# A change to a kernel

A Trainium2 kernel in Tile. Each change is traced through the code before it is run; then its result is given, and at the end why.

## The inputs

From the reference program:

~~~python
kernel_name = 'mk_xattn_seq_d4_seqx_r4_88f8f2'
~~~

The reference program's inputs, by name, type and shape:

~~~text
x: float32 [32, 128, 1024]
ctx_4096: float32 [32, 128, 1024]
mask_Bx1x4096_ff1: float32 [32, 1, 1024]
L0_xattn_W_in: float32 [384, 128]
L0_xattn_b_in: float32 [384]
L0_xattn_W_out: float32 [128, 128]
L0_xattn_b_out: float32 [128]
L1_xattn_Wq: float32 [1024, 1024]
L1_xattn_Aq: float32 [1024, 16]
L1_xattn_Bq: float32 [16, 1024]
L1_xattn_Wk: float32 [1024, 256]
L1_xattn_Ak: float32 [1024, 16]
L1_xattn_Bk: float32 [16, 256]
L1_xattn_Wv: float32 [1024, 256]
L1_xattn_Av: float32 [1024, 16]
L1_xattn_Bv: float32 [16, 256]
L1_xattn_Wo: float32 [1024, 1024]
L1_xattn_Ao: float32 [1024, 16]
L1_xattn_Bo: float32 [16, 1024]
L2_xattn_W_in: float32 [384, 128]
L2_xattn_b_in: float32 [384]
L2_xattn_W_out: float32 [128, 128]
L2_xattn_b_out: float32 [128]
L3_xattn_W1: float32 [6, 6]
L3_xattn_g1: float32 [6]
L3_xattn_b1: float32 [6]
L3_xattn_W2: float32 [3, 6]
L3_xattn_g2: float32 [3]
L3_xattn_b2: float32 [3]
L3_xattn_W3: float32 [1, 3]
L3_xattn_g3: float32 [1]
L3_xattn_b3: float32 [1]
~~~

## The kernel

This version passes the check below.

~~~python
import math
from contextlib import ExitStack
import concourse.bass as bass
import concourse.tile as tile
from concourse import mybir
from concourse.masks import make_identity
from concourse._compat import with_exitstack
F32 = mybir.dt.float32
U32 = mybir.dt.uint32
BF16 = mybir.dt.bfloat16
F16 = mybir.dt.float16
AF = mybir.ActivationFunctionType
ALU = mybir.AluOpType
AX = mybir.AxisListType
PSUM = bass.MemoryType.PSUM
DRAM = bass.MemoryType.DRAM
P = 128
B, C, T = 32, 128, 1024
NT = T // P
NH0, CH = 8, 64
DH0 = C // NH0
NCH = T // CH
NEG = -1000000000.0
EPS = 1e-05
NH1, NKV, HD = 32, 8, 32
KV = NKV * HD
R = 16
LORA = 2.0
KN = 30
KR = 32
TINY = 1e-20
LOWEST = -3.4028234663852886e38
CT = 2 * NT
NCK = B * NT // CT
CW = CT * KN
HALF_PI = math.pi / 2.0
def bcast(ap, axis, n):
    v = ap.unsqueeze(axis)
    shape = list(v.shape)
    shape[axis] = n
    return v.to_broadcast(shape)
@with_exitstack
def stacked_xattn_kernel(ctx: ExitStack, tc: tile.TileContext, io: dict, out: bass.AP):
    nc = tc.nc
    V, S, PE = nc.vector, nc.scalar, nc.tensor
    const = ctx.enter_context(tc.tile_pool(name="const", bufs=1))
    dram1 = ctx.enter_context(tc.tile_pool(name="dram1", bufs=1, space=DRAM))
    ident = const.tile([P, P], F32, name="ident")
    make_identity(nc, ident)
    eps_t = const.tile([P, 1], F32, name="eps_t")
    V.memset(eps_t, EPS)
    def small(name, n):
        t = const.tile([P, n], F32, name=name)
        nc.sync.dma_start(t, io[name].partition_broadcast(P))
        return t
    W1, g1, b1 = small("W1", 36), small("g1", 6), small("b1", 6)
    W2, g2, b2 = small("W2", 18), small("g2", 3), small("b2", 3)
    W3, g3, b3 = small("W3", 3), small("g3", 1), small("b3", 1)
    u1 = const.tile([P, 6, 3], F32, name="u1")
    ub = const.tile([P, 6], F32, name="ub")
    W1v = W1.rearrange("p (j i) -> p j i", i=6)
    V.tensor_reduce(ub, W1v[:, :, 3:6], AX.X, ALU.add)
    V.tensor_scalar(ub, ub, 1.0 / 3.0, None, ALU.mult)
    V.tensor_tensor(u1, W1v[:, :, 0:3], W1v[:, :, 3:6], ALU.add)
    V.tensor_tensor(u1, u1, bcast(ub, 2, 3), ALU.subtract)
    st1 = const.tile([P, 6, NCK, 6], F32, name="st1")
    NG = P // 4
    hl_d = dram1.tile([P, B, 2, NT * NG], BF16, name="hl_d")
    hi_d = dram1.tile([B * NT, KR, P], BF16, name="hi_d")
    co_d = dram1.tile([P, NCK, CW * 3], F32, name="co_d")
    att_d = dram1.tile([P, B * NT * KR], F32, name="att_d")
    x3_d = dram1.tile([P, B * NT * C], F32, name="x3_d")
    NKB, SW = T // P, 256
    w1_d = {n: dram1.tile([T // SW, P, NKB * SW], F32, name=f"w1_{n}") for n in "qo"}
    sa = ExitStack()
    l3 = sa.enter_context(tc.tile_pool(name="l3", bufs=1))
    kw = sa.enter_context(tc.tile_pool(name="kw", bufs=2))
    kq = sa.enter_context(tc.tile_pool(name="kq", bufs=1))
    w1p = sa.enter_context(tc.tile_pool(name="w1p", bufs=1))
    wts = sa.enter_context(tc.tile_pool(name="wts", bufs=1))
    wst = sa.enter_context(tc.tile_pool(name="wst", bufs=3))
    ins = sa.enter_context(tc.tile_pool(name="ins", bufs=1))
    act = sa.enter_context(tc.tile_pool(name="act", bufs=4))
    wk = sa.enter_context(tc.tile_pool(name="wk", bufs=1))
    tn = sa.enter_context(tc.tile_pool(name="tn", bufs=2))
    pd_ps = sa.enter_context(tc.tile_pool(name="pd_ps", bufs=2, space=PSUM))
    g_ps = sa.enter_context(tc.tile_pool(name="g_ps", bufs=1, space=PSUM))
    mm_ps = sa.enter_context(tc.tile_pool(name="mm_ps", bufs=2, space=PSUM))
    sc_ps = sa.enter_context(tc.tile_pool(name="sc_ps", bufs=2, space=PSUM))
    tr_ps = sa.enter_context(tc.tile_pool(name="tr_ps", bufs=1, space=PSUM))
    neg_one = l3.tile([P, 1], F32, name="neg_one")
    V.memset(neg_one, -1.0)
    ident16 = l3.tile([P, P], BF16, name="ident16")
    V.tensor_copy(ident16, ident)
    ones16 = l3.tile([P, P], BF16, name="ones16")
    V.memset(ones16, 1.0)
    xes = [l3.tile([P, NT, P], BF16, name=f"xe{i}") for i in range(2)]
    for xe in xes:
        V.memset(xe, 0.0)
    of_tile = l3.tile([3 * NT, NT], BF16, name="of_tile")
    with nc.allow_low_precision("0 and 1"):
        V.tensor_reduce(
            of_tile, ident[0 : 3 * NT, 0 : 3 * NT].rearrange("p (t i) -> p t i", i=3), AX.X, ALU.add
        )
    quad = l3.tile([P, 1], F32, name="quad")
    for q in range(4):
        V.memset(quad[32 * q : 32 * q + 32, :], 8.0 * q)
    cent = l3.tile([P, B * NT, 3], F32, name="cent")
    nc.sync.dma_start(cent, io["pts"].rearrange("(t p) i -> p t i", p=P))
    ctab = l3.tile([P, B, 3, 3, NT], BF16, name="ctab")
    rest = act.tile([P, B, 3, NT], F32, name="rest", tag="a4")
    V.tensor_copy(rest, cent.rearrange("p (b l) i -> p b i l", l=NT))
    for i in range(3):
        V.tensor_copy(ctab[:, :, :, i, :], rest)
        if i < 2:
            V.tensor_tensor(rest, rest, ctab[:, :, :, i, :], ALU.subtract)
    iota_p = l3.tile([P, 1], F32, name="iota_p")
    nc.gpsimd.iota(iota_p, pattern=[[0, 1]], base=0, channel_multiplier=1, allow_small_or_imprecise_dtypes=True)
    iota_l = l3.tile([P, NT, KN], BF16, name="iota_l")
    nc.gpsimd.iota(
        iota_l, pattern=[[1, NT], [0, KN]], base=0, channel_multiplier=0, allow_small_or_imprecise_dtypes=True
    )
    def work(tag):
        return w1p.tile([P, CW], F32, name=tag, tag=tag)
    def norms(b):
        p = ins.tile([P, T], F32, name="cx", bufs=2)
        nc.sync.dma_start(p, io["ctx"][b])
        sq = kq.tile([P, T], F32, name="sq")
        S.activation(sq, p, AF.Square)
        xx_ps = g_ps.tile([P, NT], F32, name="xx_ps", tag="g")
        for t in range(NT):
            PE.matmul(xx_ps[:, t : t + 1], sq[:, t * P : t * P + P], neg_one, start=True, stop=True)
        nxx = kw.tile([P, NT], F32, name="nxx")
        S.copy(nxx, xx_ps)
        rx = kq.tile([P, NT], F32, name="rx")
        S.activation(rx, xx_ps, AF.Copy, scale=0.5)
        xp = kq.tile([P, NT, 3], BF16, name="xp")
        for i in range(3):
            nc.gpsimd.tensor_copy(xp[:, :, i], rx)
            if i < 2:
                nc.gpsimd.tensor_tensor(rx, rx, xp[:, :, i], ALU.subtract)
        xt_ps = g_ps.tile([3 * NT, P], BF16, name="xt_ps", tag="g")
        PE.transpose(xt_ps, xp.rearrange("p t i -> p (t i)"), ident16)
        xr = kq.tile([3 * NT, P], BF16, name="xr")
        S.copy(xr, xt_ps)
        xe = xes[b % 2]
        nc.gpsimd.tensor_tensor(xe[0 : 3 * NT], bcast(xr, 1, NT), bcast(of_tile, 2, P), ALU.mult)
        return p, nxx, xe
    def topk(b, p, nxx, xe):
        idx = kw.tile([P, NT, KR], U32, name="idx")
        for t in range(NT):
            v = kw.tile([P, T], F32, name="v")
            for h in range(2):
                s = slice(512 * h, 512 * h + 512)
                pd = pd_ps.tile([P, 512], F32, name="pd")
                PE.matmul(pd, p[:, t * P : t * P + P], p[:, s], start=True, stop=False)
                PE.matmul(
                    pd, ones16, xe[:, 4 * h : 4 * h + 4, :].rearrange("p t n -> p (t n)"), start=False, stop=True
                )
                S.activation(v[:, s], pd, AF.Identity, bias=nxx[:, t : t + 1], scale=2.0)
            top = kw.tile([P, 8], F32, name="top")
            for r in range(KR // 8):
                ix = idx[:, t, 8 * r : 8 * r + 8]
                V.max(top, v)
                V.max_index(ix, top, v)
                if r < KR // 8 - 1:
                    V.match_replace(v, top, v, LOWEST)
            if t < NT - 1:
                yield
        n = slice(b * NT, (b + 1) * NT)
        ixt = kq.tile([P, NT, NG], U32, name="ixt")
        V.transpose(ixt.rearrange("p t g -> p (t g)"), idx.rearrange("p t k -> p (t k)"))
        u = kq.tile([P, NT, NG], U32, name="u")
        V.tensor_scalar(u, ixt, P - 1, None, ALU.bitwise_and)
        hl = kw.tile([P, 2, NT, NG], BF16, name="hl")
        V.tensor_copy(hl[:, 0], u)
        for q in range(4):
            h = slice(q * NG, q * NG + NG)
            nc.sync.dma_start(hi_d[n, :, h].rearrange("t k g -> k t g"), hl[h, 0])
        V.tensor_scalar(u, ixt, 7, None, ALU.logical_shift_right)
        V.tensor_scalar(hl[:, 1], u, quad, None, ALU.add)
        nc.sync.dma_start(hl_d[:, b], hl.rearrange("p e t g -> p e (t g)"))
        V.tensor_scalar(idx, idx, 7, None, ALU.logical_shift_right)
        lof = kw.tile([P, NT, KR], BF16, name="lof")
        V.tensor_copy(lof, idx)
        lofs[b] = lof
        yield
    lofs, cos = {}, {}
    def gather(b):
        H = KN // 2
        if b % 2 == 0:
            cos[b // 2] = kw.tile([P, CW, 3], F32, name="co")
        co = cos[b // 2]
        lof = lofs.pop(b)
        for t in range(NT):
            el = kw.tile([P, NT, KN], BF16, name="el")
            V.tensor_tensor(el, iota_l, bcast(lof[:, t, 0:KN], 1, NT), ALU.is_equal)
            for h in range(2):
                ks = slice(h * H, (h + 1) * H)
                oh = kw.tile([P, H, P], BF16, name="oh")
                nc.sync.dma_start(
                    oh.rearrange("p k n -> p (k n)"),
                    hi_d[b * NT + t, ks, :].rearrange("k n -> (k n)").partition_broadcast(P),
                )
                V.tensor_scalar(oh, oh, iota_p, None, ALU.is_equal)
                sel = kw.tile([P, H, 9, NT], F32, name="sel")
                for k0 in range(0, H, 5):
                    gps = g_ps.tile([P, 5, 9 * NT], F32, name="gps", tag="g")
                    for k in range(5):
                        PE.matmul(
                            gps[:, k, :],
                            oh[:, k0 + k, :],
                            ctab[:, b].rearrange("p i e l -> p (i e l)"),
                            start=True,
                            stop=True,
                        )
                    S.copy(sel[:, k0 : k0 + 5].rearrange("p k i l -> p k (i l)"), gps)
                a = sel.rearrange("p k (i e) l -> p (k i) e l", e=3)
                a0 = a[:, :, 0, :]
                G = nc.gpsimd
                G.tensor_tensor(a0, a0, a[:, :, 1, :], ALU.add)
                G.tensor_tensor(a0, a0, a[:, :, 2, :], ALU.add)
                a3 = a0.rearrange("p (k i) l -> p k i l", i=3)
                G.tensor_tensor(a3, a3, bcast(el[:, :, ks].rearrange("p l k -> p k l"), 2, 3), ALU.mult)
                G.tensor_tensor(a0[:, :, 0:4], a0[:, :, 0:4], a0[:, :, 4:8], ALU.add)
                G.tensor_tensor(a0[:, :, 0:2], a0[:, :, 0:2], a0[:, :, 2:4], ALU.add)
                c0 = ((b % 2) * NT + t) * KN + h * H
                G.tensor_tensor(
                    co[:, c0 : c0 + H, :].rearrange("p k i -> p (k i)"), a0[:, :, 0], a0[:, :, 1], ALU.add
                )
            yield
    def atan2(dst, y, x, signed_x):
        ay, q, t = work("ay"), work("q"), work("t")
        S.activation(ay, y, AF.Abs)
        if signed_x:
            ax = work("ax")
            S.activation(ax, x, AF.Abs)
        else:
            ax = x
        V.tensor_tensor(q, ax, ay, ALU.max)
        V.reciprocal(q, q)
        V.tensor_tensor(t, ax, ay, ALU.min)
        V.tensor_tensor(q, q, t, ALU.mult)
        S.activation(q, q, AF.Arctan)
        V.tensor_tensor(t, ay, ax, ALU.is_gt)
        V.tensor_scalar(t, t, -2.0, None, ALU.mult)
        V.scalar_tensor_tensor(q, t, 1.0, q, ALU.add, ALU.mult)
        V.scalar_tensor_tensor(q, t, -HALF_PI / 2.0, q, ALU.mult, ALU.add)
        if signed_x:
            V.tensor_scalar(t, x, 0.0, -2.0, ALU.is_lt, ALU.mult)
            V.scalar_tensor_tensor(q, t, 1.0, q, ALU.add, ALU.mult)
            V.scalar_tensor_tensor(q, t, -HALF_PI, q, ALU.mult, ALU.add)
        V.tensor_scalar(t, y, 0.0, -2.0, ALU.is_lt, ALU.mult)
        V.scalar_tensor_tensor(dst, t, 1.0, q, ALU.add, ALU.mult)
    def sph(c):
        cc = cos.pop(c)
        rel = []
        for i in range(3):
            d = work(f"r{i}")
            nc.gpsimd.tensor_tensor(
                d.rearrange("p (t k) -> p t k", k=KN),
                cc[:, :, i].rearrange("p (t k) -> p t k", k=KN),
                bcast(cent[:, c * CT : c * CT + CT, i], 2, KN),
                ALU.subtract,
            )
            rel.append(d)
        xr, yr, zr = rel
        s2, r2, w = work("s2"), work("rr"), work("w")
        S.activation(s2, xr, AF.Square)
        S.activation(w, yr, AF.Square)
        V.tensor_tensor(s2, s2, w, ALU.add)
        S.activation(w, zr, AF.Square)
        V.tensor_tensor(r2, s2, w, ALU.add)
        sxy = work("sxy")
        V.tensor_scalar(sxy, s2, TINY, None, ALU.max)
        S.activation(sxy, sxy, AF.Sqrt)
        V.tensor_scalar(w, r2, TINY, None, ALU.max)
        S.activation(cc[:, :, 0], w, AF.Sqrt)
        for y, x, q2 in ((zr, sxy, r2), (yr, xr, s2)):
            V.scalar_tensor_tensor(y, q2, TINY, y, ALU.is_ge, ALU.mult)
            V.scalar_tensor_tensor(x, q2, TINY, x, ALU.is_ge, ALU.mult)
            V.scalar_tensor_tensor(x, q2, TINY, x, ALU.is_lt, ALU.add)
        atan2(cc[:, :, 1], zr, sxy, False)
        atan2(cc[:, :, 2], yr, xr, True)
        for i in range(3):
            V.bn_stats(st1[:, i, c, :], cc[:, :, i])
            h = work(f"r{i}")
            nc.gpsimd.tensor_tensor(h, cc[:, :, (i + 1) % 3], cc[:, :, (i + 2) % 3], ALU.add)
            V.bn_stats(st1[:, 3 + i, c, :], h)
        nc.sync.dma_start(co_d[:, c], cc.rearrange("p n i -> p (n i)"))
    m_half = wts.tile([P, 1], F32, name="m_half")
    V.memset(m_half, -0.5)
    pm = wts.tile([P, 2], F32, name="pm")
    V.tensor_reduce(pm, ident.rearrange("p (g h d) -> p h g d", h=2, d=DH0), AX.XY, ALU.add)
    half = wts.tile([P, P], BF16, name="half")
    V.memset(half, 0.0)
    mkey = wts.tile([P, NCH // 2, CH], BF16, name="mkey")
    V.memset(mkey, 0.0)
    parts, left = [], NEG * math.sqrt(DH0)
    for i in range(3):
        m, e = math.frexp(left)
        parts.append(math.ldexp(float(int(m * 256)), e - 8))
        left -= parts[i]
    assert left == 0.0
    for d in range(2):
        hb = act.tile([P, 3, P], BF16, name=f"hb{d}", tag="a4")
        V.memset(hb, 0.0)
        for i in range(3):
            V.memset(hb[:, i, d * CH : d * CH + CH], parts[i])
            nc.sync.dma_start(half[3 * d + i : 3 * d + i + 1, :], hb[0:1, i, :])
    lw = {}
    for L in (0, 2):
        wi = wts.tile([P, 3 * C], F32, name=f"wi{L}")
        nc.sync.dma_start(wi, io[f"WiT{L}"])
        wo = wts.tile([P, C], F32, name=f"wo{L}")
        nc.sync.dma_start(wo, io[f"WoT{L}"])
        bi = wts.tile([P, 3], F32, name=f"bi{L}")
        nc.sync.dma_start(bi, io[f"bi{L}"])
        bk = wts.tile([P, 2], F32, name=f"bk{L}")
        V.tensor_scalar(bk, pm, bi[:, 1:2], None, ALU.mult)
        bo = wts.tile([P, 1], F32, name=f"bo{L}")
        nc.sync.dma_start(bo, io[f"bo{L}"])
        lw[L] = (wi, wo, bi, bk, bo)
    wkk = wts.tile([P, NKB, KV], F32, name="wkk")
    wv = wts.tile([P, NKB, KV], F32, name="wv")
    for nm, n in (("q", T), ("k", KV), ("v", KV), ("o", T)):
        at = act.tile([R, T], F32, name=f"at_{nm}", tag="a4")
        nc.sync.dma_start(at, io[f"A{nm}T"])
        bt = act.tile([R, n], F32, name=f"bt_{nm}", tag="a4")
        nc.sync.dma_start(bt, io[f"B{nm}"])
        for j in range(n // SW):
            c0 = j * SW
            w = {"k": wkk, "v": wv}.get(nm)
            if w is None:
                w = wst.tile([P, NKB, SW], F32, name="w1")
            nc.sync.dma_start(w, io[f"W{nm}"].rearrange("(k p) n -> p k n", p=P)[:, :, c0 : c0 + SW])
            for kb in range(NKB):
                ps = mm_ps.tile([P, SW], F32, name="lora_ps", tag="mm")
                PE.matmul(ps, at[:, kb * P : kb * P + P], bt[:, c0 : c0 + SW], start=True, stop=True)
                V.scalar_tensor_tensor(w[:, kb, :], ps, LORA, w[:, kb, :], ALU.mult, ALU.add)
            if nm in "qo":
                nc.sync.dma_start(w1_d[nm][j], w.rearrange("p k n -> p (k n)"))
    def w1_slice(nm, j):
        w = wst.tile([P, NKB, SW], F32, name="w1")
        nc.sync.dma_start(w.rearrange("p k n -> p (k n)"), w1_d[nm][j])
        return w
    vb = wts.tile([P, NCH, NH0 // 2, 2 * DH0 + 2], F32, name="vb")
    V.memset(vb, 0.0)
    for h in range(2):
        V.memset(vb[h * CH : h * CH + CH, :, :, 2 * DH0 + h : 2 * DH0 + h + 1], 1.0)
    vt = wts.tile([P, NKV, HD + 1], F32, name="vt")
    V.memset(vt, 1.0)
    def transposed(s4):
        ps = tr_ps.tile([P, 4, P], F32, name="tr", tag="tr")
        for j in range(4):
            PE.transpose(ps[:, j, :], s4[:, j * P : j * P + P], ident)
        return ps
    def weights_of(sps, nh, scale):
        n = sps.shape[2]
        mx = tn.tile([P, nh], F32, name="mx", tag=f"mx{nh}")
        V.tensor_reduce(mx, sps, AX.X, ALU.max)
        s = wk.tile([P, nh, n], F32, name="s", tag="s", bufs=2)
        V.tensor_tensor(s, sps, bcast(mx, 2, n), ALU.subtract)
        S.activation(s, s, AF.Exp, scale=scale)
        pt = wk.tile([P, 4, P], F32, name="pt", tag="pt", bufs=2)
        S.copy(pt, transposed(s.rearrange("p h k -> p (h k)")))
        return pt
    def chunk_attention(L, cx, mrow, mkey, xin):
        wi, wo, bi, bk, bo = lw[L]
        q = act.tile([P, T], F32, name="q", tag="a4")
        k = wk.tile([P, 2, T], F32, name="k")
        for h in range(2):
            s = slice(512 * h, 512 * h + 512)
            ps = mm_ps.tile([P, 512], F32, name="q_ps", tag="mm")
            PE.matmul(ps, wi[:, 0:C], cx[:, s], start=True, stop=True)
            S.activation(q[:, s], ps, AF.Identity, bias=bi[:, 0:1])
            ps = mm_ps.tile([P, 512], F32, name="k_ps", tag="mm")
            PE.matmul(ps, wi[:, C : 2 * C], cx[:, s], start=True, stop=True)
            for e in range(2):
                S.activation(k[:, e, s], ps, AF.Identity, bias=bk[:, e : e + 1], scale=pm[:, e : e + 1])
        yield
        wvh = wi[:, 2 * C : 3 * C].rearrange("p (g h d) -> p h g d", h=2, d=DH0)
        for g in range(2):
            ps = mm_ps.tile([P, NCH // 2, NH0 // 2, DH0], F32, name="v_ps", tag="mm")
            for j in range(NCH // 2):
                c0 = (g * (NCH // 2) + j) * CH
                for e in range(2):
                    PE.matmul(
                        ps[e * CH : e * CH + CH, j, :, :], cx[:, c0 : c0 + CH], wvh[:, e], start=True, stop=True
                    )
            for e in range(2):
                h = slice(e * CH, e * CH + CH)
                S.copy(vb[h, g * (NCH // 2) : (g + 1) * (NCH // 2), :, e * DH0 : (e + 1) * DH0], ps[h])
            yield
        ot = act.tile([P, T], F32, name="ot", tag="a4")
        for h in range(2):
            on = wk.tile([P, 4, C], F32, name="on")
            for g in range(4):
                if g % 2 == 0:
                    sps = [sc_ps.tile([P, 4, 2, CH], F32, name="s0_ps", tag="sc") for _ in range(2)]
                    for pr in range(4):
                        for d in range(2):
                            t0 = (8 * h + 2 * pr + d) * CH
                            for j in range(2):
                                r = slice(32 * (g + j), 32 * (g + j) + 32)
                                PE.matmul(
                                    sps[j][d * CH : d * CH + CH, pr, :, :],
                                    q[r, t0 : t0 + CH],
                                    k[r, :, t0 : t0 + CH],
                                    start=(pr == 0),
                                    stop=False,
                                )
                    for j in range(2):
                        PE.matmul(
                            sps[j], half, bcast(mkey[:, 4 * h : 4 * h + 4, :], 2, 2), start=False, stop=True
                        )
                    yield
                pt = weights_of(sps[g % 2].rearrange("p a e n -> p (a e) n"), NH0, 1.0 / math.sqrt(DH0))
                if g % 2 == 0:
                    ops = mm_ps.tile([P, 2, 4, 2 * DH0 + 2], F32, name="o0_ps", tag="mm")
                for pr in range(4):
                    for d in range(2):
                        PE.matmul(
                            ops[d * CH : d * CH + CH, g % 2, pr, :],
                            pt[:, pr, d * CH : d * CH + CH],
                            vb[:, 8 * h + 2 * pr + d, g, :],
                            start=True,
                            stop=True,
                        )
                if g % 2 == 1:
                    rc = tn.tile([P, 2, 4, 2], F32, name="rc0")
                    V.reciprocal(rc, ops[:, :, :, 2 * DH0 :])
                    for j in range(2):
                        c0 = (g - 1 + j) * 2 * DH0
                        V.tensor_tensor(
                            on[:, :, c0 : c0 + 2 * DH0].rearrange("p a (e d) -> p a e d", d=DH0),
                            ops[:, j, :, 0 : 2 * DH0].rearrange("p a (e d) -> p a e d", d=DH0),
                            bcast(rc[:, j], 3, DH0),
                            ALU.mult,
                        )
                yield
            S.activation(
                ot[:, 512 * h : 512 * h + 512],
                transposed(on.rearrange("p a c -> p (a c)")),
                AF.Identity,
                bias=bi[:, 2:3],
            )
        y = act.tile([P, T], F32, name="y", tag="a4")
        stt = tn.tile([P, 2, 6], F32, name="ln_st")
        for h in range(2):
            s = slice(512 * h, 512 * h + 512)
            ps = mm_ps.tile([P, 512], F32, name="out_ps", tag="mm")
            PE.matmul(ps, wo, ot[:, s], start=True, stop=True)
            V.scalar_tensor_tensor(y[:, s], ps, bo, mrow[:, s], ALU.add, ALU.mult)
            nc.gpsimd.tensor_tensor(y[:, s], y[:, s], xin[:, s], ALU.add)
            V.bn_stats(stt[:, h, :], y[:, s])
        mv = tn.tile([P, 2], F32, name="ln_mv")
        V.bn_aggr(mv, stt.rearrange("p h s -> p (h s)"))
        rs = tn.tile([P, 1], F32, name="ln_rs")
        nc.gpsimd.tensor_scalar(rs, mv[:, 1:2], EPS, None, ALU.add)
        nc.gpsimd.tensor_tensor(rs, rs, m_half, ALU.pow)
        V.tensor_scalar(y, y, mv[:, 0:1], rs, ALU.subtract, ALU.mult)
        yield y
    def grouped_attention(x1, cxt):
        xt = act.tile([P, NKB, P], F32, name="xt", tag="a4")
        for h in range(2):
            S.copy(xt[:, 4 * h : 4 * h + 4, :], transposed(x1[:, 512 * h : 512 * h + 512]))
        qt = act.tile([P, 8, P], F32, name="qt", tag="a4")
        yield
        for G in range(2):
            ps = mm_ps.tile([P, 4, P], F32, name="q1_ps", tag="mm")
            for i in range(4):
                if i % 2 == 0:
                    w = w1_slice("q", 2 * G + i // 2)
                for kb in range(NKB):
                    PE.matmul(
                        ps[:, i, :],
                        w[:, kb, i % 2 * P : i % 2 * P + P],
                        xt[:, kb, :],
                        start=(kb == 0),
                        stop=(kb == NKB - 1),
                    )
                if i % 2 == 1:
                    yield
            S.copy(qt[:, 4 * G : 4 * G + 4, :], ps)
        kt = wk.tile([P, 2, P], F32, name="kt")
        ps = mm_ps.tile([P, 2, P], F32, name="k1_ps", tag="mm")
        for G in range(2):
            for kb in range(NKB):
                PE.matmul(
                    ps[:, G, :], wkk[:, kb, G * P : G * P + P], cxt[:, kb, :], start=(kb == 0), stop=(kb == NKB - 1)
                )
        S.copy(kt, ps)
        yield
        ps = mm_ps.tile([P, NKV, HD], F32, name="v1_ps", tag="mm")
        for kb in range(NKB):
            PE.matmul(ps, cxt[:, kb, :], wv[:, kb, :], start=(kb == 0), stop=(kb == NKB - 1))
        S.copy(vt[:, :, 0:HD], ps)
        on = act.tile([P, 2, 4, 4, HD], F32, name="on1", tag="a4")
        ct = act.tile([P, 8, P], F32, name="ct", tag="a4")
        for G in range(2):
            for m in range(4):
                if m % 2 == 0:
                    sps = [sc_ps.tile([P, 4, P], F32, name="s1_ps", tag="sc") for _ in range(2)]
                    for i in range(4):
                        for j in range(2):
                            r = slice((m + j) * HD, (m + j) * HD + HD)
                            PE.matmul(sps[j][:, i, :], qt[r, 4 * G + i, :], kt[r, G, :], start=True, stop=True)
                    yield
                pt = weights_of(sps[m % 2], 4, 1.0 / math.sqrt(HD))
                if m % 2 == 0:
                    ops = mm_ps.tile([P, 2, 4, HD + 1], F32, name="o1_ps", tag="mm")
                for i in range(4):
                    PE.matmul(ops[:, m % 2, i, :], pt[:, i, :], vt[:, 4 * G + m, :], start=True, stop=True)
                if m % 2 == 1:
                    rc = tn.tile([P, 2, 4], F32, name="rc1")
                    V.reciprocal(rc, ops[:, :, :, HD])
                    V.tensor_tensor(
                        on[:, G, :, m - 1 : m + 1, :].rearrange("p i m d -> p m i d"),
                        ops[:, :, :, 0:HD],
                        bcast(rc, 3, HD),
                        ALU.mult,
                    )
                yield
            S.copy(ct[:, 4 * G : 4 * G + 4, :], transposed(on[:, G].rearrange("p i m d -> p (i m d)")))
        x2 = act.tile([P, T], F32, name="x2", tag="a4")
        for h in range(2):
            ps = mm_ps.tile([P, 2, SW], F32, name="o2_ps", tag="mm")
            for j in range(2):
                w = w1_slice("o", 2 * h + j)
                for kb in range(8):
                    PE.matmul(ps[:, j, :], ct[:, kb, :], w[:, kb, :], start=(kb == 0), stop=(kb == 7))
                yield
            s = slice(512 * h, 512 * h + 512)
            V.tensor_tensor(x2[:, s], ps.rearrange("p j n -> p (j n)"), x1[:, s], ALU.add)
        yield x2
    def layers(b, cx):
        xin = ins.tile([P, T], F32, name="xin")
        nc.sync.dma_start(xin, io["x"][b])
        cxt = ins.tile([P, NKB, P], F32, name="cxt")
        nc.sync.dma_start(cxt, io["ctxT"][b].rearrange("(k p) s -> p k s", p=P))
        mrow = ins.tile([P, T], F32, name="mrow")
        nc.sync.dma_start(mrow, io["mask"][b].partition_broadcast(P))
        mk = ins.tile([6, NCH // 2, CH], F32, name="mk")
        for d in range(2):
            nc.sync.dma_start(
                mk[3 * d : 3 * d + 3],
                io["mask"][b].rearrange("(a d n) -> d a n", d=2, n=CH)[d].partition_broadcast(3),
            )
        nc.gpsimd.tensor_scalar(mkey[0:6], mk, 0.0, None, ALU.is_le)
        for x1 in chunk_attention(0, cx, mrow, mkey, xin):
            yield
        for x2 in grouped_attention(x1, cxt):
            yield
        for x3 in chunk_attention(2, cx, mrow, mkey, x2):
            yield
        x3t = act.tile([P, NT, C], F32, name="x3t", tag="a4")
        for h in range(2):
            S.copy(x3t[:, 4 * h : 4 * h + 4, :], transposed(x3[:, 512 * h : 512 * h + 512]))
        nc.sync.dma_start(x3_d[:, b * NT * C : (b + 1) * NT * C], x3t.rearrange("p t c -> p (t c)"))
        yield
    ready = {0: norms(0)}
    def neighbours(b):
        first = topk(b, *ready[b]) if b < B else iter(())
        second = gather(b - 1) if b > 0 else iter(())
        for t in range(NT):
            next(first, None)
            next(second, None)
            if t == NT // 2 and b + 1 < B:
                ready[b + 1] = norms(b + 1)
            yield
        if b > 0 and b % 2 == 0:
            sph(b // 2 - 1)
            yield
    LS = 58
    for b in range(B + 1):
        near = neighbours(b)
        next(near, None)
        done = 1
        for n, _ in enumerate(layers(b, ready[b][0]) if b < B else ()):
            while done * LS < (n + 1) * (NT + 1):
                next(near, None)
                done += 1
        for _ in near:
            pass
    sa.close()
    with ExitStack() as st:
        l3 = st.enter_context(tc.tile_pool(name="bn", bufs=1))
        kw = st.enter_context(tc.tile_pool(name="bw", bufs=2))
        w1p = st.enter_context(tc.tile_pool(name="bx", bufs=2))
        sm_ps = st.enter_context(tc.tile_pool(name="sm_ps", bufs=1, space=PSUM))
        mean_ones = l3.tile([P, P], F32, name="mean_ones")
        V.memset(mean_ones, 1.0 / P)
        st2 = l3.tile([P, 3, NCK, 6], F32, name="st2")
        st3 = l3.tile([P, 1, NCK, 6], F32, name="st3")
        co = l3.tile([P, B * NT * KN, 3], F32, name="co")
        for c in range(NCK):
            nc.sync.dma_start(co[:, c * CW : c * CW + CW, :].rearrange("p n i -> p (n i)"), co_d[:, c])
        def work(tag):
            return w1p.tile([P, CW], F32, name=tag, tag=tag)
        def moments(name, stats, n):
            mv = l3.tile([P, n, 2], F32, name=f"mv_{name}")
            for j in range(n):
                V.bn_aggr(mv[:, j, :], stats[:, j, :, :].rearrange("p c s -> p (c s)"))
            mps = sm_ps.tile([P, 2 * n], F32, name=f"mps_{name}", tag="mps")
            mu = l3.tile([P, n], F32, name=f"mu_{name}")
            d = l3.tile([P, n], F32, name=f"d_{name}")
            V.tensor_copy(d, mv[:, :, 0])
            PE.matmul(mps[:, 0:n], mean_ones, d, start=True, stop=True)
            V.tensor_copy(mu, mps[:, 0:n])
            V.tensor_tensor(d, d, mu, ALU.subtract)
            V.tensor_tensor(d, d, d, ALU.mult)
            V.tensor_tensor(d, d, mv[:, :, 1], ALU.add)
            PE.matmul(mps[:, n : 2 * n], mean_ones, d, start=True, stop=True)
            V.tensor_copy(d, mps[:, n : 2 * n])
            return mu, d
        def bn_coefs(name, mu, var, n, g, bb):
            a = l3.tile([P, n], F32, name=f"a_{name}")
            cst = l3.tile([P, n], F32, name=f"c_{name}")
            S.activation(a, var, AF.Sqrt, bias=eps_t)
            V.reciprocal(a, a)
            V.tensor_tensor(a, a, g, ALU.mult)
            V.tensor_tensor(cst, mu, a, ALU.mult)
            V.tensor_tensor(cst, bb, cst, ALU.subtract)
            return a, cst
        def layer1_moments():
            m6, v6 = moments("1", st1, 6)
            mu = l3.tile([P, 6], F32, name="mu_u")
            var = l3.tile([P, 6, 2], F32, name="var_u")
            w = l3.tile([P, 6, 3], F32, name="w_u")
            V.tensor_tensor(w, u1, bcast(m6[:, 0:3], 1, 6), ALU.mult)
            V.tensor_reduce(mu, w, AX.X, ALU.add)
            V.tensor_tensor(w, u1, u1, ALU.mult)
            V.tensor_tensor(w, w, bcast(v6[:, 0:3], 1, 6), ALU.mult)
            V.tensor_reduce(var[:, :, 0], w, AX.X, ALU.add)
            for i in range(3):
                j, k = (i + 1) % 3, (i + 2) % 3
                V.tensor_tensor(w[:, :, i], u1[:, :, j], u1[:, :, k], ALU.mult)
                for n in (j, k):
                    V.tensor_tensor(v6[:, 3 + i : 4 + i], v6[:, 3 + i : 4 + i], v6[:, n : n + 1], ALU.subtract)
            V.tensor_tensor(w, w, bcast(v6[:, 3:6], 1, 6), ALU.mult)
            V.tensor_reduce(var[:, :, 1], w, AX.X, ALU.add)
            V.tensor_tensor(var[:, :, 0], var[:, :, 0], var[:, :, 1], ALU.add)
            V.tensor_scalar(var[:, :, 0], var[:, :, 0], 0.0, None, ALU.max)
            return mu, var[:, :, 0]
        def lrelu(dst, z):
            V.scalar_tensor_tensor(dst, z, 0.2, z, ALU.mult, ALU.max)
        a1, c1 = bn_coefs("1", *layer1_moments(), 6, g1, b1)
        ua = l3.tile([P, 6, 3], F32, name="ua")
        V.tensor_tensor(ua, u1, bcast(a1, 2, 3), ALU.mult)
        for c in range(NCK):
            cc = co[:, c * CW : c * CW + CW, :]
            acc = [work(f"r{i}") for i in range(3)]
            for j in range(6):
                z = work("h")
                S.activation(z, cc[:, :, 0], AF.Identity, scale=ua[:, j, 0:1], bias=c1[:, j : j + 1])
                for i in (1, 2):
                    V.scalar_tensor_tensor(z, cc[:, :, i], ua[:, j, i : i + 1], z, ALU.mult, ALU.add)
                y = work("q")
                lrelu(y, z)
                for i in range(3):
                    wij = W2[:, 6 * i + j : 6 * i + j + 1]
                    if j == 0:
                        S.activation(acc[i], y, AF.Copy, scale=wij)
                    else:
                        dst = cc[:, :, i] if j == 5 else acc[i]
                        V.scalar_tensor_tensor(dst, y, wij, acc[i], ALU.mult, ALU.add)
            for i in range(3):
                V.bn_stats(st2[:, i, c, :], cc[:, :, i])
        a2, c2 = bn_coefs("2", *moments("2", st2, 3), 3, g2, b2)
        for c in range(NCK):
            cc = co[:, c * CW : c * CW + CW, :]
            acc = work("r0")
            for i in range(3):
                z = work("h")
                S.activation(z, cc[:, :, i], AF.Identity, scale=a2[:, i : i + 1], bias=c2[:, i : i + 1])
                y = work("q")
                lrelu(y, z)
                if i == 0:
                    S.activation(acc, y, AF.Copy, scale=W3[:, 0:1])
                else:
                    dst = cc[:, :, 0] if i == 2 else acc
                    V.scalar_tensor_tensor(dst, y, W3[:, i : i + 1], acc, ALU.mult, ALU.add)
            V.bn_stats(st3[:, 0, c, :], cc[:, :, 0])
        a3, c3 = bn_coefs("3", *moments("3", st3, 1), 1, g3, b3)
        for c in range(NCK):
            cc = co[:, c * CW : c * CW + CW, :]
            z, y = work("h"), work("q")
            S.activation(z, cc[:, :, 0], AF.Identity, scale=a3, bias=c3)
            lrelu(y, z)
            yv = y.rearrange("p (t k) -> p t k", k=KN)
            mx = kw.tile([P, CT], F32, name="mx3")
            V.tensor_reduce(mx, yv, AX.X, ALU.max)
            V.tensor_tensor(yv, yv, bcast(mx, 2, KN), ALU.subtract)
            S.activation(y, y, AF.Exp)
            sm = kw.tile([P, CT], F32, name="sm3")
            V.tensor_reduce(sm, yv, AX.X, ALU.add)
            V.reciprocal(sm, sm)
            yp = kw.tile([P, CT, KR], F32, name="yp")
            V.memset(yp[:, :, KN:KR], 0.0)
            V.tensor_tensor(yp[:, :, 0:KN], yv, bcast(sm, 2, KN), ALU.mult)
            nc.sync.dma_start(att_d[:, c * CT * KR : (c + 1) * CT * KR], yp.rearrange("p t k -> p (t k)"))
    ag = ctx.enter_context(tc.tile_pool(name="ag", bufs=1))
    ab = ctx.enter_context(tc.tile_pool(name="ab", bufs=2))
    at_ps = ctx.enter_context(tc.tile_pool(name="at_ps", bufs=2, space=PSUM))
    po_ps = ctx.enter_context(tc.tile_pool(name="po_ps", bufs=2, space=PSUM))
    AS = 32768.0
    iot_hi = ag.tile([P, P, NG], BF16, name="iot_hi")
    nc.gpsimd.iota(iot_hi, pattern=[[1, P], [0, NG]], base=0, channel_multiplier=0,
                   allow_small_or_imprecise_dtypes=True)
    iot_lo = ag.tile([P, 32, NG], BF16, name="iot_lo")
    nc.gpsimd.iota(iot_lo, pattern=[[1, 32], [0, NG]], base=0, channel_multiplier=0,
                   allow_small_or_imprecise_dtypes=True)
    def rows_of(b, T4, x3t, wt):
        po = po_ps.tile([P, 4 * P], F32, name="po")
        for l in range(NT):
            PE.matmul(
                po,
                x3t[:, l, :],
                wt[:, l, :, :].rearrange("p t n -> p (t n)"),
                start=(l == 0),
                stop=(l == NT - 1),
            )
            if l % 2 == 1 and l < NT - 1:
                yield
        oc = ab.tile([P, 4, P], F32, name="oc")
        S.copy(oc, po.rearrange("p (t n) -> p t n", n=P))
        tr = po_ps.tile([P, 4, C], F32, name="tro")
        for t4 in range(4):
            PE.transpose(tr[:, t4, :], oc[:, t4, :], ident)
        y = ab.tile([P, 4, C], F32, name="yo")
        V.tensor_tensor(y, tr, x3t[:, 4 * T4 : 4 * T4 + 4, :], ALU.add)
        nc.sync.dma_start(out[b].rearrange("(t p) c -> p t c", p=P)[:, 4 * T4 : 4 * T4 + 4, :], y)
        yield
    before = iter(())
    def sums(b, before):
        x3t = ab.tile([P, NT, C], F32, name="x3t", bufs=3)
        nc.sync.dma_start(x3t, x3_d[:, b * NT * C : (b + 1) * NT * C])
        at = ab.tile([P, NT * KR], F32, name="att")
        nc.sync.dma_start(at, att_d[:, b * NT * KR : (b + 1) * NT * KR])
        hl = ab.tile([P, 2, NT, NG], BF16, name="hl")
        nc.sync.dma_start(hl.rearrange("p e t g -> p e (t g)"), hl_d[:, b])
        att = ab.tile([P, NT * KR], F32, name="attt")
        V.transpose(att, at)
        ap = ab.tile([P, 2, NT * KR], F16, name="ap")
        V.tensor_scalar(att, att, AS, None, ALU.mult)
        V.tensor_copy(ap[:, 0, :], att)
        V.tensor_tensor(att, att, ap[:, 0, :], ALU.subtract)
        V.tensor_copy(ap[:, 1, :], att)
        for T4 in range(NT // 4):
            wt = ab.tile([P, NT, 4, P], F32, name="wt")
            for t4 in range(4):
                t = 4 * T4 + t4
                oh = ab.tile([P, P, NG], F16, name="oh")
                V.tensor_tensor(oh, iot_hi, bcast(hl[:, 0, t, :], 1, P), ALU.is_equal)
                wm = ab.tile([P, 32, NG], F16, name="wm")
                V.tensor_tensor(wm, iot_lo, bcast(hl[:, 1, t, :], 1, 32), ALU.is_equal)
                wp = ab.tile([P, 2, 32, NG], F16, name="wp")
                for i in range(2):
                    V.tensor_tensor(
                        wp[:, i, :, :], wm, bcast(ap[:, i, t * NG : (t + 1) * NG], 1, 32), ALU.mult
                    )
                ps = at_ps.tile([P, NG, 32], F32, name="at_ps")
                for g in range(NG):
                    for i in range(2):
                        PE.matmul(ps[:, g, :], oh[:, :, g], wp[:, i, :, g], start=(i == 0), stop=(i == 1))
                next(before, None)
                S.activation(
                    wt[:, :, t4, :].rearrange("p l (q g) -> p l q g", g=NG),
                    ps.rearrange("p g (q l) -> p l q g", l=NT),
                    AF.Copy,
                    scale=1.0 / AS,
                )
            before = rows_of(b, T4, x3t, wt)
        return before
    for b in range(B):
        before = sums(b, before)
    for _ in before:
        pass
def kernel(**inputs):
    import numpy as np
    import concourse.bacc as bacc
    from concourse.bass_utils import run_bass_kernel_spmd
    a = {k: np.asarray(v) for k, v in inputs.items()}
    c = a["ctx_4096"]
    arrays = {
        "x": a["x"],
        "ctx": c,
        "ctxT": c.transpose(0, 2, 1),
        "pts": c[:, :3, :].transpose(0, 2, 1).reshape(B * T, 3),
        "mask": a["mask_Bx1x4096_ff1"].reshape(B, T),
    }
    for L in (0, 2):
        arrays[f"WiT{L}"] = a[f"L{L}_xattn_W_in"].T
        arrays[f"WoT{L}"] = a[f"L{L}_xattn_W_out"].T
        arrays[f"bi{L}"] = a[f"L{L}_xattn_b_in"].reshape(3, C).T
        arrays[f"bo{L}"] = a[f"L{L}_xattn_b_out"].reshape(C, 1)
    def by_blocks(w):
        return w.reshape(2, 4, 4, HD, -1).transpose(0, 2, 1, 3, 4).reshape(w.shape)
    for n in "qkvo":
        W, A, Bm = (a[f"L1_xattn_{m}{n}"] for m in "WAB")
        if n == "q":
            W, Bm = by_blocks(W.T).T, by_blocks(Bm.T).T
        if n == "o":
            W, A = by_blocks(W), by_blocks(A)
        arrays[f"W{n}"], arrays[f"A{n}T"], arrays[f"B{n}"] = W, A.T, Bm
    for n in ("W1", "g1", "b1", "W2", "g2", "b2", "W3", "g3", "b3"):
        arrays[n] = a[f"L3_xattn_{n}"].reshape(-1)
    nc = bacc.Bacc("TRN2", target_bir_lowering=False, num_devices=1)
    feed, io = {}, {}
    for name, v in arrays.items():
        v = np.ascontiguousarray(v)
        feed[f"in_{name}"] = v
        io[name] = nc.dram_tensor(f"in_{name}", v.shape, mybir.dt.from_np(v.dtype), kind="ExternalInput").ap()
    out = nc.dram_tensor("out", (B, T, C), F32, kind="ExternalOutput").ap()
    with tile.TileContext(nc) as tc:
        stacked_xattn_kernel(tc, io, out)
    r = run_bass_kernel_spmd(nc, [feed], core_ids=[0])
    return np.ascontiguousarray(np.asarray(r.results[0]["out"]).transpose(0, 2, 1))
~~~

## The check

Each version is built for the chip and then run in the instruction-level simulator with its race detector on. The run must end, and the outputs must be finite and agree with the reference within bounds. A version can fail by a data race, a semaphore race, a deadlock, NaN or inf, wrong values, a read of memory that it has not written, or a refusal by the build. The simulator fills memory that was never written with NaN and refuses most reads of bytes that still belong to an earlier tile. Tile gives a tile its slot at its first write; tiles of one tag take their slots in the order in which the code first writes them, while other ready work may be reordered; a deadlock over slots is found when the kernel is built. The race detector takes semaphore waits and drains, with what follows from them, as order. Queue order serves between TensorE's matmuls and transposes, except in the row-tile case below; on another engine it does not order a compute instruction's write after an earlier compute instruction's read, whatever the distance. It also counts as data races, when nothing orders them, two engines on one PSUM bank and 32-partition quadrant, reads included; two matmuls from different row tiles of one tiling mode into one bank and quadrant; and two Pool instructions in which different Q7 cores both read or both write the same 16 partitions, the cores being counted from each operand's start partition. A wait on an engine's compute instruction covers its earlier compute instructions. Most reads of SBUF or PSUM bytes last written under another tensor's name are refused, padding included.

## Change 1, to the kernel above

~~~diff
--- before.py
+++ after.py
@@ -1,4 +1,5 @@
 import math
+from collections import deque
 from contextlib import ExitStack
 import concourse.bass as bass
 import concourse.tile as tile
@@ -704,51 +705,76 @@
     ab = ctx.enter_context(tc.tile_pool(name="ab", bufs=2))
     at_ps = ctx.enter_context(tc.tile_pool(name="at_ps", bufs=2, space=PSUM))
     po_ps = ctx.enter_context(tc.tile_pool(name="po_ps", bufs=2, space=PSUM))
-    AS = 32768.0
+    AS, XS = 32768.0, 1024.0
+    assert XS * math.sqrt(T) < 65504.0
     iot_hi = ag.tile([P, P, NG], BF16, name="iot_hi")
     nc.gpsimd.iota(iot_hi, pattern=[[1, P], [0, NG]], base=0, channel_multiplier=0,
                    allow_small_or_imprecise_dtypes=True)
     iot_lo = ag.tile([P, 32, NG], BF16, name="iot_lo")
     nc.gpsimd.iota(iot_lo, pattern=[[1, 32], [0, NG]], base=0, channel_multiplier=0,
                    allow_small_or_imprecise_dtypes=True)
-    def rows_of(b, T4, x3t, wt):
-        po = po_ps.tile([P, 4 * P], F32, name="po")
-        for l in range(NT):
-            PE.matmul(
-                po,
-                x3t[:, l, :],
-                wt[:, l, :, :].rearrange("p t n -> p (t n)"),
-                start=(l == 0),
-                stop=(l == NT - 1),
+    def ordered(ins):
+        tc.keep_in_program_order(ins)
+    steps, done = deque(), []
+    def dense(b, T4, x3t, xs, wt):
+        po = []
+        def product(n):
+            l, i, j = n // 4, n // 2 % 2, n % 2
+            if n == 0:
+                po.append(po_ps.tile([P, 4 * P], F32, name="po"))
+            ordered(
+                PE.matmul(
+                    po[0],
+                    xs[:, i, l, :],
+                    wt[:, j, l, :, :].rearrange("p t n -> p (t n)"),
+                    start=(n == 0),
+                    stop=(n == 4 * NT - 1),
+                )
             )
-            if l % 2 == 1 and l < NT - 1:
-                yield
-        oc = ab.tile([P, 4, P], F32, name="oc")
-        S.copy(oc, po.rearrange("p (t n) -> p t n", n=P))
-        tr = po_ps.tile([P, 4, C], F32, name="tro")
-        for t4 in range(4):
-            PE.transpose(tr[:, t4, :], oc[:, t4, :], ident)
-        y = ab.tile([P, 4, C], F32, name="yo")
-        V.tensor_tensor(y, tr, x3t[:, 4 * T4 : 4 * T4 + 4, :], ALU.add)
-        nc.sync.dma_start(out[b].rearrange("(t p) c -> p t c", p=P)[:, 4 * T4 : 4 * T4 + 4, :], y)
-        yield
-    before = iter(())
-    def sums(b, before):
+            if n == 4 * NT - 1:
+                oc = ab.tile([P, 4, P], F32, name="oc")
+                S.activation(oc, po[0].rearrange("p (t n) -> p t n", n=P), AF.Copy, scale=1.0 / (AS * XS))
+                done.append(lambda: rows(oc))
+            elif n == 4 and done:
+                done.pop()()
+        def rows(oc):
+            tr = po_ps.tile([P, 4, C], F32, name="tro", bufs=1)
+            for t4 in range(4):
+                ordered(PE.transpose(tr[:, t4, :], oc[:, t4, :], ident))
+            y = ab.tile([P, 4, C], F32, name="yo")
+            V.tensor_tensor(y, tr, x3t[:, 4 * T4 : 4 * T4 + 4, :], ALU.add)
+            nc.sync.dma_start(out[b].rearrange("(t p) c -> p t c", p=P)[:, 4 * T4 : 4 * T4 + 4, :], y)
+        for n in range(4 * NT):
+            steps.append(lambda n=n: product(n))
+    def load(b):
         x3t = ab.tile([P, NT, C], F32, name="x3t", bufs=3)
         nc.sync.dma_start(x3t, x3_d[:, b * NT * C : (b + 1) * NT * C])
         at = ab.tile([P, NT * KR], F32, name="att")
         nc.sync.dma_start(at, att_d[:, b * NT * KR : (b + 1) * NT * KR])
         hl = ab.tile([P, 2, NT, NG], BF16, name="hl")
         nc.sync.dma_start(hl.rearrange("p e t g -> p e (t g)"), hl_d[:, b])
+        G = nc.gpsimd
         att = ab.tile([P, NT * KR], F32, name="attt")
         V.transpose(att, at)
         ap = ab.tile([P, 2, NT * KR], F16, name="ap")
-        V.tensor_scalar(att, att, AS, None, ALU.mult)
-        V.tensor_copy(ap[:, 0, :], att)
-        V.tensor_tensor(att, att, ap[:, 0, :], ALU.subtract)
-        V.tensor_copy(ap[:, 1, :], att)
+        G.tensor_scalar(att, att, AS, None, ALU.mult)
+        G.tensor_copy(ap[:, 0, :], att)
+        G.tensor_tensor(att, att, ap[:, 0, :], ALU.subtract)
+        G.tensor_copy(ap[:, 1, :], att)
+        xs = ab.tile([P, 2, NT, C], F16, name="xs", bufs=3)
+        xr = ab.tile([P, NT, C], F32, name="xr")
+        G.tensor_scalar(xr, x3t, XS, None, ALU.mult)
+        S.copy(xs[:, 0], xr)
+        G.tensor_tensor(xr, xr, xs[:, 0], ALU.subtract)
+        S.copy(xs[:, 1], xr)
+        return x3t, xs, hl, ap
+    ready = load(0)
+    for b in range(B):
+        x3t, xs, hl, ap = ready
         for T4 in range(NT // 4):
-            wt = ab.tile([P, NT, 4, P], F32, name="wt")
+            if T4 == 1 and b + 1 < B:
+                ready = load(b + 1)
+            wt = ab.tile([P, 2, NT, 4, P], F16, name="wt", bufs=3)
             for t4 in range(4):
                 t = 4 * T4 + t4
                 oh = ab.tile([P, P, NG], F16, name="oh")
@@ -756,27 +782,30 @@
                 wm = ab.tile([P, 32, NG], F16, name="wm")
                 V.tensor_tensor(wm, iot_lo, bcast(hl[:, 1, t, :], 1, 32), ALU.is_equal)
                 wp = ab.tile([P, 2, 32, NG], F16, name="wp")
-                for i in range(2):
-                    V.tensor_tensor(
-                        wp[:, i, :, :], wm, bcast(ap[:, i, t * NG : (t + 1) * NG], 1, 32), ALU.mult
-                    )
-                ps = at_ps.tile([P, NG, 32], F32, name="at_ps")
-                for g in range(NG):
+                V.tensor_tensor(
+                    wp, bcast(wm, 1, 2), bcast(ap[:, :, t * NG : (t + 1) * NG], 2, 32), ALU.mult
+                )
+                for h in range(2):
+                    ps = at_ps.tile([P, NG // 2, 2, 32], F32, name="at_ps")
+                    for g in range(NG // 2):
+                        gg = h * (NG // 2) + g
+                        ordered(PE.matmul(ps[:, g], oh[:, :, gg], wp[:, :, :, gg], start=True, stop=True))
+                        if gg % 4 == 3 and steps:
+                            steps.popleft()()
                     for i in range(2):
-                        PE.matmul(ps[:, g, :], oh[:, :, g], wp[:, i, :, g], start=(i == 0), stop=(i == 1))
-                next(before, None)
-                S.activation(
-                    wt[:, :, t4, :].rearrange("p l (q g) -> p l q g", g=NG),
-                    ps.rearrange("p g (q l) -> p l q g", l=NT),
-                    AF.Copy,
-                    scale=1.0 / AS,
-                )
-            before = rows_of(b, T4, x3t, wt)
-        return before
-    for b in range(B):
-        before = sums(b, before)
-    for _ in before:
-        pass
+                        S.copy(
+                            wt[:, i, :, t4, :].rearrange("p l (q g) -> p l q g", g=NG)[
+                                :, :, :, h * (NG // 2) : (h + 1) * (NG // 2)
+                            ],
+                            ps[:, :, i, :].rearrange("p g (q l) -> p l q g", l=NT),
+                        )
+                if t4 == 0 and (b, T4) != (0, 0):
+                    dense(*last)
+            last = (b, T4, x3t, xs, wt)
+    dense(*last)
+    while steps:
+        steps.popleft()()
+    done.pop()()
 def kernel(**inputs):
     import numpy as np
     import concourse.bacc as bacc
~~~

### Trace

**Step 1. The hunks in order.**
- Import: `deque` is added.
- Constants: `XS = 1024.0` and an assert on `XS * math.sqrt(T)`.
- `rows_of` becomes `dense`, 32 deferred `product(n)` closures in `steps`, with `rows(oc)` held in `done`. `po` keeps 2 buffers, `tro` takes `bufs=1`. Each TensorE instruction passes through `tc.keep_in_program_order`.
- `load(b)`: the `att` arithmetic moves to Pool. New `xs` F16 (3 buffers) and `xr` F32 (2 buffers).
- Main loop: `wt` becomes F16 `[P, 2, NT, 4, P]` with 3 buffers, one `wp` multiply replaces two, `ps` is `[P, 16, 2, 32]` twice per `t`, and the scaling moves to `oc`.
- Tail: the queue is drained, then `done.pop()()`.

**Step 2. Names.** `done` was an int in the layer loop, and `steps, done = deque(), []` rebinds it after that loop ends. `ready` was read by `neighbours`. Can a live generator see the tuple? `for _ in near: pass` exhausts each one. The `oc` in `lambda: rows(oc)` is the local of the single `n == 31` call, and `n=n` fixes each index.

**Step 3. PSUM space and bank edges.** NG = 32, so `ps` holds 16·2·32 = 1024 fp32 = 4 KiB, two banks. Two buffers take 4 banks, `po` 2, `tro` 1: 7 of 8. One matmul writes `ps[:, g]`, 64 columns or 256 bytes. g = 7 ends at byte 2048 and g = 8 starts the second bank, so none crosses. Each uses `start=True`, which clears its bank's bits, but nothing accumulates in `ps`. Cleared bits do not alter data already written by earlier g.

**Step 4. Accumulation in `po`.** `start=(n == 0)` and `stop=(n == 31)`, with at-matmuls and transposes between. They write other banks, and the Trainium skill's PSUM page limits the cleared region to the bank written. `l = n // 4, i = n // 2 % 2, j = n % 2`: n = 0 gives (0,0,0), n = 17 gives (4,0,1), n = 31 gives (7,1,1). All 8·2·2 triples occur once.

**Step 5. The queue by hand.** Pops occur at gg = 3, 7, ..., 31, eight per t4.
- (0,0): `steps` is empty throughout. Nothing is pushed, as the guard excludes it, and `last` is set.
- (0,1): t4 = 0 pops nothing, then `dense(0,0)` pushes 32. t4 = 1..3 pop 24.
- (1,0): t4 = 0 pops the other 8. n = 31 creates `oc` and fills `done`. Then `dense(0,1)` is pushed; at t4 = 1 its n = 4 pops `done` and emits `rows`.
- (31,1) ends with 8 left, and `dense(*last)` makes 40. The first 8 append one closure, n = 4 removes it, n = 31 appends the last, and the final `done.pop()()` takes it.

No output block is lost or repeated: 64 blocks, 64 `rows`.

**Step 6. Does a deferred read outlive its slot?**
- `wt` number k is first written at its own t4 = 0. The products of k−3 end in t4 = 0 of k−1, before that. Three slots suffice.
- `xs` of b+1 is written at (b,1) start. It takes the slot of b−2, whose last product ran in t4 = 0 of (b−1,1). `xs` of b−1 still has 8 products to go, but holds another slot.
- `x3t` of b−2 is last read by `rows` at (b−1,1), t4 = 1, before (b,1) loads b+1.
- `hl` and `ap` of b−1 end with (b−1,1), before `load(b + 1)` needs their two-buffer slots.
- `oc` k is read at n = 4 of k+1, before `oc` k+2 exists.

**Step 7. Could the forced TensorE order close a cycle over slots?** Each `ps` waits on the Scalar copies of the one two back. Those copies need a `wt` slot, released by earlier products. A product needs `wt` k−1, whose copies precede it in the code. A transpose needs `oc`, drained from `po` earlier. The one `tro` slot waits on the earlier Vector add, which waits on a `yo` slot and its DMA. Every dependency points backwards in program order, so the chain does not turn round.

**Step 8. SBUF.** Per partition in `ab`: x3t 12288, att, hl, attt and ap 2048 each, xs 12288, xr 8192, wt 49152, oh 16384, wm 4096, wp 8192, oc and yo 4096 each: 126976 bytes. `ag` adds 10240 and `const` a few KiB. That is far under 208 KiB.

**Step 9. Operands.** The new Pool instructions touch only `att`, `ap`, `xr`, `x3t` and `xs`, all SBUF, all from partition 0, so each core keeps its 16 partitions. `wp` is `[P,2,32,32]`; `bcast(wm, 1, 2)` and `bcast(ap[...], 2, 32)` give the same shape with three free dimensions. The Scalar copy reads `[P,8,4,16]` with steps 1, 8, 64 and writes steps 512, 32, 1: three dimensions each, F16 into SBUF. The product has both operands F16 and 512 output columns, one bank. Mixed F32 and F16 inputs are elementwise on Pool, which converts.

**Step 10. Indices.** `ps[:, :, i, :]` regrouped with l = 8 puts (q, l) from lo = 8q + l. The destination column is q·32 + g, with g offset by 16h and `gg` matching it. Both h halves cover g 0..31, and i covers both parts, so `wt` is wholly written before its first product.

**Step 11. Range and rounding.** The top-k indices of one point select distinct columns, so each `ps` entry is a single one-hot product of an F16 value, and the F16 copy is exact. `ap` is at most 32768. `x3` leaves a normalisation over 1024 elements without gain, so |x3| < 32 and `xr` < 32768, under 65504. Two F16 parts keep about 22 bits of each factor. The sum stays near 2^30, fine in fp32. `scale=1.0 / (AS * XS)` is 2^-25, exact. The residual `x3t` added in `rows` is unscaled, as required.

**Step 12. Ordering across engines.** `xr` is written by Pool, read by Scalar, rewritten by Pool, then read by Scalar. All accesses are through pool tiles whose waits are generated, including write after read. Scalar reads of `ps` and TensorE writes of the next `ps` or `po` meet in different banks. `tro` is read by Vector alone, and its next transposes wait on the slot.

**Step 13. The new call.** `tc.keep_in_program_order(ins)` receives what `PE.matmul` and `PE.transpose` return. Its definition is not among the printed lines, and the Trainium skill does not say; nothing printed contradicts its name.

**Step 14. Weighing.** No fault was found. The riskiest new access is the delayed product read of `xs` and `wt` after later tiles of those tags are begun; `bufs=3` on each closes it by the counts in step 6. The residual risk is the unseen ordering call at build time. The forecast is that the version should pass.

Verdict before the run: it passes the check (chance of passing: 84 in 100).

### Result

The version passed the check. It also gave the right result on a Trainium2 chip.

## Why change 1 passed

A near version deadlocked:

~~~text
DeadlockException: Deadlock detected!
Tile x3t_69478 (needed by I-69479, InstDMACopy from kernel.py::749) is waiting for a slot of tag 'x3t' (without tag= or offset=, a tile's tag is its name) of pool 'ab' (bufs=3); all of that tag's slots are held by x3t_68107, x3t_68564, x3t_69021.
Tile hl_69939 (needed by I-69940, InstDMACopy from kernel.py::753) is waiting for a slot of tag 'hl' (without tag= or offset=, a tile's tag is its name) of pool 'ab' (bufs=2); all of that tag's slots are held by hl_69025, hl_69482.
[cut]
~~~

From that version to this one:

~~~diff
--- before.py
+++ after.py
@@ -716,5 +716,5 @@
     def ordered(ins):
         tc.keep_in_program_order(ins)
-    steps = deque()
+    steps, done = deque(), []
     def dense(b, T4, x3t, xs, wt):
         po = []
@@ -735,5 +735,7 @@
                 oc = ab.tile([P, 4, P], F32, name="oc")
                 S.activation(oc, po[0].rearrange("p (t n) -> p t n", n=P), AF.Copy, scale=1.0 / (AS * XS))
-                steps.insert(min(4, len(steps)), lambda: rows(oc))
+                done.append(lambda: rows(oc))
+            elif n == 4 and done:
+                done.pop()()
         def rows(oc):
             tr = po_ps.tile([P, 4, C], F32, name="tro", bufs=1)
@@ -804,4 +806,5 @@
     while steps:
         steps.popleft()()
+    done.pop()()
 def kernel(**inputs):
     import numpy as np
~~~

The easiest place to break is the slot balance under forced TensorE order. A block offers 4·8 = 32 pops and `dense` queues 32 products, so 8 remain at each block's end. Thus `wt` k−3 is read out in `t4 == 0` of k−1, and x3t of b−2 is released before `load(b + 1)`. The line that holds this is `elif n == 4 and done: done.pop()()`: the transposes ride on a product and cost no pop.

The near version ran `steps.insert(min(4, len(steps)), lambda: rows(oc))`, making 33 entries per block against 32 pops. Its backlog goes 8, 9, 10 and upward. By recount, at block 36 of 64, counted from 0, the last product of `wt` k−3 is for the first time still queued after the eight pops of `t4 == 0`, while the copies into `wt` k need its slot. That product sits later in the kept TensorE order, behind matmuls whose `ps` slots wait on that copy: a cycle.

The message shows all three x3t slots and both hl slots held. Those stalled loads are likely downstream of the `wt` cycle; the message is cut and prints no `wt` line. The deciding rule is slot release against program order, from the code and the message.

The trace in hindsight. The forecast was right. Steps 5, 6 and 7 decided it: eight pops per `t4`, 8 products left per block, three slots for `wt` and `xs`, and no dependency on later code. Recounted, these agree, as do 126976 bytes and 7 PSUM banks. Step 5 did not remark that its balance is exact, with no pop to spare, which is where the near version failed. Step 13 rested on the unprinted `tc.keep_in_program_order`; step 7 assumed its meaning. The result settles that the call builds, and that the range and rounding of step 11 hold on these inputs, on the chip too.

To carry over. When deferred work is drained a fixed number of entries per block under a kept engine order, count entries added against entries drained per block; an excess of one entry grows until some tag's slots run out.
